# A change to a kernel

A Trainium2 kernel in raw Bass. Each change is traced through the code before it is run; then its result is given, and at the end why.

## The inputs

From the reference program:

~~~python
kernel_name = 'mk_seq_preln_d2_jaxref_r8_f60ef3'
~~~

The reference program's inputs, by name, type and shape:

~~~text
L0_attn_x: float32 [2, 1024, 128]
L0_attn_Wq: float32 [128, 128]
L0_attn_Wkv: float32 [128, 256]
L0_attn_Wo: float32 [128, 128]
L0_ffn_Wg: float32 [128, 16]
L0_ffn_bg: float32 [16]
L0_ffn_W1: float32 [16, 128, 512]
L0_ffn_b1: float32 [16, 512]
L0_ffn_W2: float32 [16, 512, 128]
L0_ffn_b2: float32 [16, 128]
L1_attn_W_in: float32 [128, 256]
L1_attn_conv_x_w: float32 [128, 1, 4]
L1_attn_conv_x_b: float32 [128]
L1_attn_conv_z_w: float32 [128, 1, 4]
L1_attn_conv_z_b: float32 [128]
L1_attn_W_q: float32 [128, 96]
L1_attn_W_k: float32 [128, 96]
L1_attn_W_v: float32 [128, 192]
L1_attn_W_g: float32 [128, 192]
L1_attn_W_gk: float32 [128, 4]
L1_attn_W_b: float32 [128, 4]
L1_attn_b_b: float32 [4]
L1_attn_A_log: float32 [4]
L1_attn_dt_bias: float32 [4]
L1_attn_g_norm_w: float32 [48]
L1_attn_W_so: float32 [192, 128]
L1_attn_W_out: float32 [256, 128]
L1_ffn_W_r: float32 [128, 128]
L1_ffn_W_k: float32 [128, 128]
L1_ffn_W_v: float32 [128, 128]
L1_ffn_mu_r: float32 [128]
L1_ffn_mu_k: float32 [128]
~~~

## The kernel

This version passes the check below. Parts that the changes do not touch are left out, as marked.

~~~python
from contextlib import ExitStack
import concourse.bass as bass
from concourse import mybir
F32 = mybir.dt.float32
BF16 = mybir.dt.bfloat16
I32 = mybir.dt.int32
U32 = mybir.dt.uint32
ALU = mybir.AluOpType
ACT = mybir.ActivationFunctionType
AX = mybir.AxisListType
P = 128
B, S, D = 2, 1024, 128
NT = B * S
NB = NT // P
BPB = S // P
EPS = 1e-5
H, HD = 16, 8
HG = 4
GR = H // HG
NU = B * GR
SCALE = HD ** -0.5
NPART = 3
Q_TERM = [0, 0, 0, 1, 1, 2]
K_TERM = [0, 1, 2, 0, 1, 0]
NTERM = len(Q_TERM)
KROWS = NTERM * HD
KROWS_M = KROWS + NPART
MASK_VAL = -50000.0
TWO_ONES = 1.0 + 0x3F80 / 2 ** 23
E, FF = 16, 512
CAP = -(-NT // E)
FC = FF // P
WSLOT = 4
CH = 32
NC = S // CH
GH, DK, DV = 4, 24, 48
def score_tiles():
    for a in range(HG // 2):
        for qb in range(BPB):
            n = (qb + 1) * P
            for k0 in range(0, n, 512):
                for j in range(2):
                    yield a, j, qb, k0, min(512, n - k0)
def prob_tiles():
    for c in range(S // 512):
        for kb in range(4 * c + 4):
            q0 = max(kb * P, c * 512)
            yield c, kb, q0, (c + 1) * 512 - q0
STILES = list(score_tiles())
PTILES = list(prob_tiles())
NS = len(STILES)
NPT = len(PTILES)
C0T = 4
S_COLS = sum(x[4] for x in STILES)
LEAD = 3072
SLOTS = [(kind, i) for i in range(NPT) for kind in ("p0", "p1", "v0", "v1")]
def v_halves(i):
    c, kb, q0, w = PTILES[i]
    first = q0 - c * 512
    mid = first if kb == 0 else first + (w // 2 + P - 1) // P * P
    return (first, mid), (mid, 512)
def slot_cost(kind, i):
    if kind[0] == "p":
        return 2 * PTILES[i][3] + (2 * P if PTILES[i][2] == PTILES[i][1] * P else 0)
    lo, hi = v_halves((i - 1) % NPT)[int(kind[1])]
    return 4 * (hi - lo)
# ... lines 67 to 81 left out
AHEAD, SENT = score_schedule()
LAST = NS - AHEAD
TURN = {1: SLOTS.index(("v1", 1)), 0: SLOTS.index(("v1", 5))}
SPREAD = {1: SLOTS.index(("p1", 3)), 0: SLOTS.index(("p1", 7))}
PROJECT = SLOTS.index(("v0", 3))
TMAX = min(s for s in range(len(SLOTS)) if SENT[s] >= LAST) + 3
class Count:
    def __init__(self, eng, sem):
        self.eng, self.sem, self.n = eng, sem, 0
    def fence(self, ins):
        self.n += 1
        ins.then_inc(self.sem, 1)
        self.eng.wait_ge(self.sem, self.n)
def program(nc, t):
    ctx = ExitStack()
    with ctx:
        def sb(name, shape, dt, stack=ctx):
            return stack.enter_context(nc.sbuf_tensor(name, shape, dt))
        def sem(name):
            return ctx.enter_context(nc.semaphore(name))
        ps = ctx.enter_context(nc.psum_tensor("ps", [P, 8, 512], F32))
        def bank(i):
            return ps[:, i, :]
        X = sb("X", [P, NB, D], F32)
        XN = sb("XN", [P, NB, D], F32)
        XT = sb("XT", [P, NT], F32)
# ... lines 108 to 112 left out
        ident = sb("ident", [P, P], F32)
        identb = sb("identb", [P, P], BF16)
        ones = sb("ones", [P, P], F32)
        x_tok = t["L0_attn_x"].rearrange("b (k p) d -> p (b k) d", p=P)
# ... lines 117 to 127 left out
        def ln_stats(v, q):
            for j in range(4 * q, 4 * q + 4):
                i = nc.vector.bn_stats(bst[:, j, :], X[:, j, :])
            v.fence(i)
            for j in range(4 * q, 4 * q + 4):
                i = nc.vector.bn_aggr(mv[:, j, :], bst[:, j, :])
            v.fence(i)
            nc.vector.tensor_scalar(ve[:, 4 * q:4 * q + 4], mv[:, 4 * q:4 * q + 4, 1], EPS, None,
                                    ALU.add).then_inc(ln_var, 1)
        def ln_power(pool, k, q):
            pool.wait_ge(ln_var, 4 * k + q + 1)
            nc.gpsimd.tensor_tensor(rstd[:, 4 * q:4 * q + 4], ve[:, 4 * q:4 * q + 4],
                                    neghalf[:, 0:4], ALU.pow).then_inc(ln_rstd, 1)
        def ln_apply(dve, k, q):
            dve.wait_ge(ln_rstd, 4 * k + q + 1)
            if k and q == 0:
                dve.wait_ge(ln_tr, 4 * k)
            for j in range(4 * q, 4 * q + 4):
                i = nc.vector.tensor_scalar(XN[:, j, :], X[:, j, :], mv[:, j, 0:1], rstd[:, j:j + 1],
                                            ALU.subtract, ALU.mult)
            i.then_inc(ln_xn, 1)
        def ln_transpose(pe, k, q, b):
            pe.wait_ge(ln_xn, 4 * k + q + 1)
            for j in range(4):
                i = nc.tensor.transpose(bank(b)[:, j * P:(j + 1) * P], XN[:, 4 * q + j, :], ident[:, :])
            i.then_inc(ln_tr, 1)
        def ln_copy(act, k, q, b):
            act.wait_ge(ln_tr, 4 * k + q + 1)
            nc.scalar.activation(XT[:, 512 * q:512 * q + 512], bank(b), ACT.Copy).then_inc(ln_xt, 1)
# ... lines 157 to 168 left out
        places = nc.dram_tensor("places", [2 * NT, D], F32, kind="Internal").ap()
        answers = nc.dram_tensor("answers", [NT, D], F32, kind="Internal").ap()
# ... lines 171 to 175 left out
        def expert_weights(sp, e):
            if e >= WSLOT:
                sp.wait_ge(b_y, e - WSLOT + 1)
            s = e % WSLOT
            sp.dma_start(W1s[:, s, :], t["L0_ffn_W1"][e]).then_inc(b_w[s], 16)
            sp.dma_start(W2s[:, s, :, :], t["L0_ffn_W2"][e].rearrange("(c p) d -> p c d", p=P)).then_inc(b_w[s], 16)
# ... lines 182 to 202 left out
        QP = sb("QP", [P, NPART, NT], BF16, actx)
        KP = sb("KP", [P, NPART, NT], BF16, actx)
        rem = sb("rem", [P, 3, 512], F32, actx)
        V = sb("V", [P, NB, D], F32, actx)
        QS = sb("QS", [P, GR, HG // 2, S], BF16, actx)
        KS = sb("KS", [P, 2, GR, HG // 2, S], BF16, actx)
        VX = sb("VX", [P, 2, BPB, HG, 32], F32, actx)
        PR = sb("PR", [P, 2, HG, 512], F32, actx)
# ... lines 211 to 214 left out
        MT = sb("MT", [NPART * HG * BPB, 2, P], BF16, actx)
        OT = sb("OT", [P, GR, S], F32, actx)
        RC = sb("RC", [P, 2, 4 * HG], F32, actx)
        Dq = nc.dram_tensor("Dq", [H, NTERM, HD, NT], BF16, kind="Internal").ap()
        Dk = nc.dram_tensor("Dk", [H, NTERM, HD, NT], BF16, kind="Internal").ap()
# ... lines 220 to 247 left out
        SB = (0, 1)
        PVB, MB = 6, 7
        LNB = (7, 6)
        def loads(sp):
            for i in range(4):
                sp.dma_start(X[:, 4 * i:4 * i + 4, :], x_tok[:, 4 * i:4 * i + 4, :]).then_inc(ld_x[i], 16)
            sp.dma_start(Wq[:, :], t["L0_attn_Wq"]).then_inc(ld_w, 16)
            sp.dma_start(Wkv[:, :], t["L0_attn_Wkv"]).then_inc(ld_w, 16)
            sp.wait_ge(a_wz, 1)
            wo = t["L0_attn_Wo"].rearrange("(g e d) n -> e d g n", g=GR, e=HG)
            for e in range(HG):
                sp.dma_start(WoP[32 * e:32 * e + HD, :, :], wo[e]).then_inc(ld_w, 16)
# ... lines 260 to 294 left out
        def max_rows(q, u):
            q.wait_ge(a_mt, u + 1)
            half = NPART * HG // 2 * BPB
            for j in range(2):
                q.dma_start(QS[64 * j + KROWS:64 * j + KROWS_M, u % GR, :, :].rearrange("n a (k p) -> n (a k) p", p=P),
                            MT[half * j:half * j + half, u % 2, :]).then_inc(a_mrow[u % 2], 16)
        def a_pool(pool, c):
# ... lines 302 to 306 left out
            for q in range(4):
                if q == 0:
                    pool.wait_ge(cst, 2)
                ln_power(pool, 0, q)
            c.fence(nc.gpsimd.memset(identb[:, :], 0.0))
            nc.gpsimd.affine_select(out=identb[:, :], in_=identb[:, :], compare_op=ALU.not_equal, fill=1.0,
                                    base=0, pattern=[[-1, P]], channel_multiplier=1).then_inc(cst, 1)
            pool.wait_ge(cst, 3)
# ... lines 315 to 342 left out
        PIECES = [(c, w) for c in range(4) for w in range(2)]
        def a_pe(pe):
            pe.wait_ge(cst, 2)
            for b in range(B):
# ... lines 347 to 352 left out
                for c in (2 * b, 2 * b + 1):
# ... lines 354 to 356 left out
                    for w in range(2):
                        n = 2 * c + w
                        if n >= 4:
                            pe.wait_ge(a_part, n - 3)
                        lhs = Wq[:, :] if w == 0 else Wkv[:, 0:D]
                        nc.tensor.matmul(bank(n % 4), lhs, XT[:, 512 * c:512 * c + 512],
                                         start=True, stop=True).then_inc(a_pps, 1)
            values(pe, 1)
            pe.wait_ge(cst, 7)
# ... lines 366 to 372 left out
            for u in range(NU):
                pe.wait_ge(a_mrow[u % 2], 32 * (u // 2 + 1))
                pe.wait_ge(a_vx, u + 1)
                for s, (kind, i) in enumerate(SLOTS):
                    for k in range(SENT[s - 1] if s else 0, SENT[s]):
                        score_piece(pe, *stream(u, k))
                    n = NPT * u + i - 1
# ... lines 380 to 401 left out
        def values(pe, b):
            for c in (2 * b, 2 * b + 1):
                if c >= 2:
                    pe.wait_ge(a_v, c - 1)
                for j in range(4):
                    i = nc.tensor.matmul(bank(4 + c % 2)[:, j * P:(j + 1) * P],
                                         XT[:, (4 * c + j) * P:(4 * c + j + 1) * P], Wkv[:, D:2 * D],
                                         start=True, stop=True)
                i.then_inc(a_vps, 1)
        def stream(u, k):
            k += AHEAD
            return u + 1 + k // NS, k % NS
        def score_piece(pe, u, i):
# ... lines 415 to 418 left out
            if i == 0:
                pe.wait_ge(a_stk[g], 16 * (4 if u < GR else 10))
            m = u * NS + i
            if m >= 2:
# ... lines 423 to 425 left out
            mm = nc.tensor.matmul(o[:, 0:n], QS[:, g, a, qb * P:(qb + 1) * P], KS[:, j, g, a, k0:k0 + n],
                                  start=True, stop=not diag)
            if diag:
                mm = nc.tensor.matmul(o[:, n - P:n], identb[:, :], maskS[:, :], start=False, stop=True)
            mm.then_inc(a_s, 1)
        def transpose_max(pe, u):
            pe.wait_ge(a_m3, u + 1)
            if u >= 1:
                pe.wait_ge(a_mt, u)
            if u >= 1:
                pe.wait_ge(a_on, 2 * u - 1)
            nc.tensor.transpose(bank(MB).bitcast(BF16)[0:NPART * HG * BPB, 0:P],
                                m3[:, u % 2, :, :, :].rearrange("p j n k -> p (j n k)"), identb[:, :]).then_inc(a_mtp, 1)
        def prob_piece(pe, u, n):
            c, kb, q0, w = PTILES[n // 2]
# ... lines 441 to 445 left out
            for j in range(2):
                mm = nc.tensor.matmul(bank(2 * (n % 2) + j)[:, 0:w], KS[:, j, g, n % 2, kb * P:(kb + 1) * P],
                                      QS[:, g, n % 2, q0:q0 + w], start=True, stop=not diag)
            for j in range(2):
                if diag:
                    mm = nc.tensor.matmul(bank(2 * (n % 2) + j)[:, 0:P], identb[:, :], maskT[:, :],
                                          start=False, stop=True)
            mm.then_inc(a_st, 1)
        def times_v(pe, u, i, half):
# ... lines 455 to 469 left out
        def turn_sums(pe, u, c):
# ... lines 471 to 477 left out
            for j in range(4):
                q0 = c * 512 + j * P
                mm = nc.tensor.matmul(bank(MB)[:, HG * j:HG * j + HG], OT[:, u % GR, q0:q0 + P], selD[:, :],
                                      start=True, stop=True)
            mm.then_inc(a_bc, 1)
        def spread_sums(pe, u, c):
            n = 2 * u + c
            pe.wait_ge(a_rc, n + 1)
            for j in range(4):
                for e in range(HG):
                    r = RC[:, n % 2, HG * j + e:HG * j + e + 1].to_broadcast([P, 32])
                    mm = nc.tensor.matmul(bank(MB)[32 * e:32 * e + 32, j * P:(j + 1) * P], r, ident[:, :],
                                          start=True, stop=True)
            mm.then_inc(a_sp, 1)
        def project_out(pe, b, kb):
            k, j = divmod(kb, 4)
            if j == 0:
                pe.wait_ge(a_on, 8 * (b + 1))
                if k or b:
                    pe.wait_ge(a_x, 2 * b + k)
            for g in range(GR):
                mm = nc.tensor.matmul(bank(MB)[:, j * P:(j + 1) * P], OT[:, g, kb * P:(kb + 1) * P],
                                      WoP[:, g, :], start=g == 0, stop=g == GR - 1)
            if j == 3:
                mm.then_inc(a_y, 1)
# ... lines 503 to 535 left out
        def dst_parts(n):
            c, w = PIECES[n]
            return (QP if w == 0 else KP), slice(512 * c, 512 * c + 512), (SCALE if w == 0 else 1.0)
        def part_hi(act, n):
            dst, cols, s = dst_parts(n)
            act.wait_ge(a_pps, n + 1)
            nc.scalar.activation(dst[:, 0, cols], bank(n % 4), ACT.Copy, scale=s).then_inc(a_hi, 1)
        def part_mid(act, n):
            dst, cols, s = dst_parts(n)
            act.wait_ge(a_rem, n + 1)
            nc.scalar.activation(dst[:, 1, cols], rem[:, n % 3, :], ACT.Copy).then_inc(a_mid, 1)
        def copy_max(act, u):
            act.wait_ge(a_mtp, u + 1)
            if u >= 2:
                act.wait_ge(a_mrow[u % 2], 32 * (u // 2))
            nc.scalar.activation(MT[:, u % 2, :], bank(MB).bitcast(BF16)[0:NPART * HG * BPB, 0:P],
                                 ACT.Copy).then_inc(a_mt, 1)
        def copy_out(act, u, c):
            act.wait_ge(a_pv, NPT * u + (C0T if c == 0 else NPT))
            if u == GR:
                act.wait_ge(a_y, 2)
            nc.scalar.activation(OT[:, u % GR, c * 512:c * 512 + 512], bank(PVB), ACT.Copy).then_inc(a_ot, 1)
# ... lines 558 to 601 left out
        def part_low(dve, n):
            dst, cols, s = dst_parts(n)
            dve.wait_ge(a_mid, n + 1)
            nc.vector.tensor_tensor(dst[:, 2, cols], rem[:, n % 3, :], dst[:, 1, cols],
                                    ALU.subtract).then_inc(a_part, 1)
        def reduce_piece(dve, u, i):
            if u >= NU:
                return
            a, j, qb, k0, n = STILES[i]
            m = u * NS + i
            if i == 0 and u >= 2:
                dve.wait_ge(a_mtp, u - 1)
            dve.wait_ge(a_s, m + 1)
            o = mx0[:, u % 2, j, a, qb:qb + 1] if k0 == 0 else mx1[:, u % 2, j, a, qb - 4:qb - 3]
            nc.vector.tensor_reduce(o, bank(4 + m % 2)[:, 0:n], AX.X, ALU.max).then_inc(a_mx, 1)
        def unit_max(dve, v, u):
            r = u % 2
            dve.wait_ge(a_mx, NS * (u + 1))
            v.fence(nc.vector.tensor_tensor(mx0[:, r, :, :, 4:8], mx0[:, r, :, :, 4:8], mx1[:, r, :, :, :], ALU.max))
            m = mx0[:, r, :, :, :].rearrange("p j a k -> p j (a k)")
            v.fence(nc.vector.tensor_scalar(m3[:, r, :, 0, :], m, -1.0, None, ALU.mult))
            v.fence(nc.vector.scalar_tensor_tensor(mr[:, r, :, :], m, -1.0, m3[:, r, :, 0, :], ALU.mult, ALU.subtract))
            v.fence(nc.vector.tensor_copy(m3[:, r, :, 1, :], mr[:, r, :, :]))
            nc.vector.tensor_tensor(m3[:, r, :, 2, :], mr[:, r, :, :], m3[:, r, :, 1, :], ALU.subtract).then_inc(a_m3, 1)
        def reciprocal(dve, u, c):
            n = 2 * u + c
            dve.wait_ge(a_bc, n + 1)
            nc.vector.reciprocal(RC[:, n % 2, :], bank(MB)[:, 0:4 * HG]).then_inc(a_rc, 1)
        def normalise(dve, u, c):
            n = 2 * u + c
            dve.wait_ge(a_sp, n + 1)
            o = OT[:, u % GR, c * 512:c * 512 + 512]
            nc.vector.tensor_tensor(o, bank(MB), o, ALU.mult).then_inc(a_on, 1)
        def residual(dve, b, k):
            dve.wait_ge(a_y, 2 * b + k + 1)
            x = X[:, 8 * b + 4 * k:8 * b + 4 * k + 4, :].rearrange("p k d -> p (k d)")
            nc.vector.tensor_tensor(x, bank(MB), x, ALU.add).then_inc(a_x, 1)
        actx.close()
        cctx = ExitStack()
        NH = NC // 2 * B
# ... lines 642 to 671 left out
        BT = sb("BT", [P, E, D], F32, bctx)
        BTT = sb("BTT", [P, 2, P], F32, bctx)
        hs = sb("hs", [P, 2, FC, P], F32, bctx)
        YS = sb("YS", [P, E, D], F32, bctx)
        G = sb("G", [P, NB, D], F32, bctx)
# ... lines 677 to 708 left out
        def answers_out(sp, i):
            sp.wait_ge(b_ys, 4 * i + 4)
            sp.dma_start(answers[512 * i:512 * i + 512, :].rearrange("(e p) d -> p e d", p=P),
                         YS[:, 4 * i:4 * i + 4, :]).then_inc(b_ans, 16)
        def b_pool(pool, c):
# ... lines 714 to 718 left out
            nc.gpsimd.iota(iotae[:, :, :], pattern=[[0, NB], [1, E]], base=0, channel_multiplier=0,
                           allow_small_or_imprecise_dtypes=True).then_inc(b_cst, 1)
            nc.gpsimd.iota(itok[:, :], pattern=[[P, NB]], base=NT, channel_multiplier=1,
                           allow_small_or_imprecise_dtypes=True).then_inc(b_cst, 1)
            c.fence(nc.gpsimd.memset(first[:, :, :], 1.0))
            nc.gpsimd.memset(first[:, :, 0:1], 0.0).then_inc(b_cst, 1)
# ... lines 725 to 739 left out
        def b_pe(pe):
# ... lines 741 to 744 left out
            for j in range(NB):
                if j % 4 == 0:
                    pe.wait_ge(ln_xt, 4 + j // 4 + 1)
                o = bank(2)[:, j * E:(j + 1) * E]
                mm = nc.tensor.matmul(o, XT[:, j * P:(j + 1) * P], Wg[:, :], start=True, stop=True)
            mm.then_inc(b_lg, 1)
            pe.wait_ge(b_oh, 1)
            pe.wait_ge(b_cst, 2)
            ohf = oh[:, :, :].rearrange("p k e -> p (k e)")
            nc.tensor.matmul(bank(3)[:, 0:NB * E], trib[:, :], ohf, start=True, stop=True)
            nc.tensor.matmul(bank(4)[:, 0:NB * E], oneb[:, :], ohf, start=True, stop=True).then_inc(b_cnt, 1)
            expert_turn(pe, 0)
            for e in range(E):
# ... lines 758 to 761 left out
                if e >= 2:
                    pe.wait_ge(b_ra, e - 1)
                    pe.wait_ge(b_rv, e - 1)
                else:
                    pe.wait_ge(b_idx, 1)
                    pe.wait_ge(b_b1, 2)
                for f in range(FC):
                    mm = nc.tensor.matmul(hidden(e, f),
                                          W1s[:, e % WSLOT, f * P:(f + 1) * P], BTT[:, e % 2, :],
                                          start=True, stop=True)
                mm.then_inc(b_h, 1)
                if e >= 1:
                    expert_answer(pe, e - 1)
            expert_answer(pe, E - 1)
        def hidden(e, f):
            return bank((2, 6)[e % 2] + f // 2)[:, f % 2 * P:(f % 2 + 1) * P]
        def expert_turn(pe, e):
            pe.wait_ge(b_ld[e // 4], 16)
            if e >= 2:
                pe.wait_ge(b_tt, e - 1)
            elif e == 0:
                pe.wait_ge(ln_xt, 8)
            nc.tensor.transpose(bank(e % 2)[:, 0:P], BT[:, e, :], ident[:, :]).then_inc(b_t, 1)
        def expert_answer(pe, e):
            pe.wait_ge(b_ra, e + 1)
            pe.wait_ge(b_rv, e + 1)
            if e >= 2:
                pe.wait_ge(b_ys, e - 1)
            o = bank(4 + e % 2)[:, 0:D]
            for f in range(FC):
                nc.tensor.matmul(o, hs[:, e % 2, f, :], W2s[:, e % WSLOT, f, :], start=f == 0, stop=False)
            nc.tensor.matmul(o, ones[0:1, :], b2r[:, e, :], start=False, stop=True).then_inc(b_y, 1)
        def b_act(act):
            for q in range(4):
# ... lines 796 to 817 left out
        def expert_copy(act, e):
            act.wait_ge(b_t, e + 1)
            if e >= 2:
                act.wait_ge(b_h, e - 1)
            nc.scalar.activation(BTT[:, e % 2, :], bank(e % 2)[:, 0:P], ACT.Copy).then_inc(b_tt, 1)
        def answer_copy(act, e):
            act.wait_ge(b_y, e + 1)
            nc.scalar.activation(YS[:, e, :], bank(4 + e % 2)[:, 0:D], ACT.Copy).then_inc(b_ys, 1)
# ... lines 826 to 834 left out
            def over(x):
                return x.unsqueeze(2).to_broadcast([P, NB, E])
# ... lines 837 to 883 left out
        HT = S // 2
        HC = NC // 2
        NPJ = 2 * DK + 2 * DV + 2
        PJG = 3
        NG = -(-NH // PJG)
        RW = DV + 32
        RG = 512 // RW
        NR = -(-NH // RG)
        LP_ = 1
        KQ = W1s[:, :, :].rearrange("p a b -> p (a b)").rearrange("p (n c) -> p n c", c=64)
        XS = W2s[:, :, :, :].rearrange("p a b c -> p (a b c)")
        ZS = XN[:, :, :].rearrange("p k d -> p (k d)")
        KN = XT[:, 0:NH * 32].rearrange("p (n k) -> p n k", k=32)
        QN = XT[:, NH * 32:2 * NH * 32].rearrange("p (n k) -> p n k", k=32)
        XC = sb("XC", [P, B, S + 3], F32, cctx)
        ZC = sb("ZC", [P, B, S + 3], F32, cctx)
        PJ = sb("PJ", [P, NH, NPJ], F32, cctx)
# ... lines 901 to 905 left out
        R = sb("R", [P, NH, RW], F32, cctx)
# ... lines 907 to 909 left out
        YT = ZC[:, :, 0:HT]
        Sx = sb("Sx", [P, B, 2, DV], F32, cctx)
        Win = sb("Win", [P, 2 * D], F32, cctx)
        WC = sb("WC", [P, GH, NPJ], F32, cctx)
        wgb = sb("wgb", [P, 2, GH], F32, cctx)
        WS = sb("WS", [P, 2, D], F32, cctx)
# ... lines 916 to 969 left out
        c_clr = sem("c_clr")
        c_x = [sem(f"c_x{b}") for b in range(B)]
        c_u = [sem(f"c_u{b}") for b in range(B)]
        c_sp = [sem(f"c_sp{b}") for b in range(B)]
        c_s = [sem(f"c_s{b}") for b in range(B)]
        c_o = [sem(f"c_o{b}") for b in range(B)]
        c_oe = sem("c_oe")
        c_gg = sem("c_gg")
        c_gw = sem("c_gw")
        c_os = sem("c_os")
        c_or = sem("c_or")
        c_ot = sem("c_ot")
        c_y = sem("c_y")
        c_ye = sem("c_ye")
        c_f = sem("c_f")
        c_fx = sem("c_fx")
        def band(h):
            return slice(32 * h, 32 * h + 32)
        def half_cols(b, hf):
            return slice(b * S + hf * HT, b * S + hf * HT + HT)
        def rowwise(x, w):
            return x.unsqueeze(2).to_broadcast([x.shape[0], NH, w])
        def c_loads(sp):
            sp.wait_ge(b_x, NB)
            sp.wait_ge(c_wz, 1)
            T = lambda n: t["L1_attn_" + n]
            jobs = [(Win[:, :], T("W_in"))]
            at = 0
            for name, w in (("W_q", DK), ("W_k", DK), ("W_v", DV), ("W_g", DV)):
                jobs.append((WC[:, :, at:at + w], T(name).rearrange("p (h k) -> p h k", h=GH)))
                at += w
            jobs += [(wgb[:, 0, :], T("W_gk")), (wgb[:, 1, :], T("W_b"))]
            wso = T("W_so")
            for h in range(GH):
                jobs.append((WS[32 * h:32 * h + 32, 0, :], wso[DV * h:DV * h + 32, :]))
                jobs.append((WS[32 * h:32 * h + DV - 32, 1, :], wso[DV * h + 32:DV * h + DV, :]))
                for i, name in enumerate(("A_log", "dt_bias", "b_b")):
                    jobs.append((par[band(h), i:i + 1],
                                 T(name)[h:h + 1].rearrange("(a b) -> a b", a=1).to_broadcast([32, 1])))
            jobs.append((Wou[:, :, :], T("W_out").rearrange("(a p) n -> p a n", p=P)))
            for i, name in enumerate(("x", "z")):
                jobs.append((cw[:, i, :], T(f"conv_{name}_w").rearrange("p a j -> p (a j)")))
                jobs.append((cb[:, i:i + 1], T(f"conv_{name}_b").rearrange("(p a) -> p a", a=1)))
            jobs.append((gn[:, :], T("g_norm_w").rearrange("(a v) -> a v", a=1).to_broadcast([P, DV])))
            for dst, src in jobs:
                sp.dma_start(dst, src).then_inc(c_ld, 16)
        C_LD = 16 * (1 + 6 + 5 * GH + 1 + 4 + 1)
        def c_pool(pool, c):
            pool.wait_ge(b_x, NB)
            pool.wait_ge(c_z, 5)
            nc.gpsimd.memset(WS[:, :, :], 0.0).then_inc(c_wz, 1)
            for q in range(4):
                ln_power(pool, 2, q)
            for x in (XC, ZC):
                nc.gpsimd.memset(x[:, :, 0:1], 0.0).then_inc(c_pad, 1)
                nc.gpsimd.memset(x[:, :, S + 1:S + 3], 0.0).then_inc(c_pad, 1)
            nc.gpsimd.memset(tri[:, :], 1.0)
            c.fence(nc.gpsimd.memset(blk[:, :], 1.0))
            b4 = lambda x: x[:, :].rearrange("p (h r) -> p h r", h=GH)
            c.fence(nc.gpsimd.affine_select(out=b4(blk), in_=b4(blk), compare_op=ALU.is_ge, fill=0.0, base=0,
                                            pattern=[[-32, GH], [0, 32]], channel_multiplier=1))
            nc.gpsimd.affine_select(out=b4(blk), in_=b4(blk), compare_op=ALU.is_ge, fill=0.0, base=31,
                                    pattern=[[32, GH], [0, 32]], channel_multiplier=-1).then_inc(c_cst, 1)
            c.fence(nc.gpsimd.affine_select(out=tri[:, :], in_=tri[:, :], compare_op=ALU.is_ge, fill=0.0, base=0,
                                            pattern=[[1, P]], channel_multiplier=-1))
            nc.gpsimd.affine_select(out=b4(tri), in_=b4(tri), compare_op=ALU.is_ge, fill=0.0, base=0,
                                    pattern=[[-32, GH], [0, 32]], channel_multiplier=1).then_inc(c_cst, 1)
            c.fence(nc.gpsimd.memset(dmask[:, :], 0.0))
            for h in range(GH):
                c.fence(nc.gpsimd.affine_select(out=dmask[band(h), :], in_=dmask[band(h), :], compare_op=ALU.is_ge,
                                                fill=-1e30, base=0, pattern=[[-1, 32]], channel_multiplier=1))
            c.fence(nc.gpsimd.memset(Os[:, :, DV:64], 0.0))
            c.fence(nc.gpsimd.memset(R[:, :, DV + DK:RW], 0.0))
            nc.gpsimd.memset(Sx[:, :, :, :], 0.0).then_inc(c_clr, 1)
            for hf in range(2):
                if hf == 0:
                    pool.wait_ge(c_xce, 8)
                    nc.gpsimd.memset(KN[:, :, DK:32], 0.0).then_inc(c_clr, 1)
                    nc.gpsimd.memset(QN[:, :, DK:32], 0.0).then_inc(c_clr, 1)
                if hf:
                    pool.wait_ge(c_tt, 1)
                c.fence(nc.gpsimd.memset(Mp[:, :, :], 0.0))
                nc.gpsimd.memset(Mp[:, :, :].rearrange("p t s -> p (t s)")[:, 0:32 * 32:33], 1.0).then_inc(c_mi, 1)
                pool.wait_ge(c_kq, hf + 1)
                if hf == 0:
                    pool.wait_ge(c_z, 5)
                else:
                    pool.wait_ge(c_w, NR)
                pool.wait_ge(c_mi, hf + 1)
                for h in (2, 3):
                    nc.gpsimd.tensor_copy(KTx[band(h), :, 32 * h:32 * h + 32], KQ[band(h), :, 0:32]).then_inc(c_kx, 1)
                    pool.wait_ge(c_kx, 2 * hf + h - 1)
                pool.wait_ge(c_n, hf + 1)
                pool.wait_ge(c_ge, hf + 1)
                pool.wait_ge(c_be, hf + 1)
                if hf:
                    for b in range(B):
                        pool.wait_ge(c_o[b], HC)
                    pool.wait_ge(c_os, 1)
                nc.gpsimd.tensor_tensor(QN[:, :, 0:DK], QN[:, :, 0:DK], rowwise(sm[:, 5, :], DK), ALU.mult
                                        ).then_inc(c_qg, 1)
                nc.gpsimd.tensor_tensor(R[:, :, 0:DV], PJ[:, :, 2 * DK:2 * DK + DV], rowwise(sm[:, 8, :], DV),
                                        ALU.mult).then_inc(c_r, 1)
                nc.gpsimd.tensor_tensor(R[:, :, DV:DV + DK], KN[:, :, 0:DK], rowwise(sm[:, 9, :], DK),
                                        ALU.mult).then_inc(c_r, 1)
                pool.wait_ge(c_r, 2 * hf + 2)
                for h in range(GH):
                    i = nc.gpsimd.tensor_tensor(KDx[band(h), :, 32 * h:32 * h + DK], KN[band(h), :, 0:DK],
                                                rowwise(sm[band(h), 6, :], DK), ALU.mult)
                    i.then_inc(c_kd, 1)
                    pool.wait_ge(c_kd, GH * hf + h + 1)
                pool.wait_ge(c_gg, hf + 1)
                nc.gpsimd.tensor_tensor(PJ[:, :, 2 * DK + DV:2 * DK + 2 * DV], PJ[:, :, 2 * DK + DV:2 * DK + 2 * DV],
                                        gn[:, :].unsqueeze(1).to_broadcast([P, NH, DV]), ALU.mult).then_inc(c_gw, 1)
        def c_pe(pe):
            for q in range(4):
                ln_transpose(pe, 2, q, (0, 1, 2, 3)[q])
            pe.wait_ge(c_ld, C_LD)
            pe.wait_ge(b_ys, E)
            for q in range(4):
                pe.wait_ge(ln_xt, 8 + q + 1)
                for w in range(2):
                    n = 2 * q + w
                    if n >= 4:
                        pe.wait_ge(c_xce, n - 3)
                    nc.tensor.matmul(bank(4 + n % 4), Win[:, w * D:(w + 1) * D], XT[:, 512 * q:512 * q + 512],
                                     start=True, stop=True).then_inc(c_xc, 1)
            for hf in range(2):
                pe.wait_ge(c_xs, 2)
                pe.wait_ge(c_wc, 1)
                for g in range(NG):
                    m = hf * NG + g
                    if m >= 2:
                        pe.wait_ge(c_pje, m - 1)
                    if hf == 1 and g == 0:
                        pe.wait_ge(c_oe, 4)
                    for i in range(min(PJG, NH - PJG * g)):
                        n = PJG * g + i
                        b, c = divmod(n, HC)
                        c0 = b * S + hf * HT + CH * c
                        for h in range(GH):
                            mm = nc.tensor.matmul(bank(m % 2)[band(h), i * NPJ:(i + 1) * NPJ], XS[:, c0:c0 + CH],
                                                  WC[:, h, :], start=True, stop=True)
                    mm.then_inc(c_pj, 1)
                pe.wait_ge(c_gk, hf + 1)
                pe.wait_ge(c_cst, 2)
                if hf == 1:
                    pe.wait_ge(c_oe, 4)
                nc.tensor.matmul(bank(6)[:, 0:NH], tri[:, :], sm[:, 2, :], start=True, stop=True)
                nc.tensor.matmul(bank(6)[:, NH:2 * NH], blk[:, :], sm[:, 2, :], start=True, stop=True).then_inc(c_gc, 1)
                pe.wait_ge(c_kx, 2 * hf + 2)
                pe.wait_ge(c_kxa, 2 * hf + 2)
                if hf == 1:
                    pe.wait_ge(c_fx, 2)
                    pe.wait_ge(c_ye, 2)
                for n in range(NH):
                    mm = nc.tensor.matmul(bank(2 + n // 8)[:, n % 8 * 64:(n % 8 + 1) * 64], KTx[:, n, :], KQ[:, n, :],
                                          start=True, stop=True)
                    if n % 8 == 7:
                        mm.then_inc(c_gr, 1)
                if hf == 0:
                    pe.wait_ge(c_dg, 1)
                    pe.wait_ge(c_xce, 8)
                    pe.wait_ge(c_gs, 1)
                    for q in range(4):
                        b, o = divmod(512 * q, S)
                        if q >= 1:
                            pe.wait_ge(c_zs, q)
                        for j in range(4):
                            mm = nc.tensor.matmul(bank(7), dgw[:, j, :], ZC[:, b, o + j:o + j + 512],
                                                  start=j == 0, stop=j == 3)
                        mm.then_inc(c_zp, 1)
                pe.wait_ge(c_tt, hf + 1)
                pe.wait_ge(c_r, 2 * hf + 2)
                for g in range(NR):
                    m = hf * NR + g
                    if g == 0:
                        pe.wait_ge(c_pje, NG * (hf + 1))
                    if m >= 2:
                        pe.wait_ge(c_we, m - 1)
                    for i in range(min(RG, NH - RG * g)):
                        n = RG * g + i
                        mm = nc.tensor.matmul(bank(g % 2)[:, i * RW:(i + 1) * RW], KTx[:, n, :], R[:, n, :],
                                              start=True, stop=True)
                    mm.then_inc(c_w, 1)
                pe.wait_ge(c_w2, hf + 1)
                pe.wait_ge(c_kd, GH * (hf + 1))
                pe.wait_ge(c_qx, hf + 1)
                pe.wait_ge(c_clr, 1)
                pe.wait_ge(c_we, NR * (hf + 1))
                pe.wait_ge(c_zs, 4)
                pe.wait_ge(c_at, hf + 1)
                for c in range(HC):
                    k = hf * HC + c
                    for b in range(B):
                        if k:
                            pe.wait_ge(c_s[b], k)
                        nc.tensor.matmul(bank(2 + b)[:, 0:DV], W2x[:, b * HC + c, :], Sx[:, b, k % 2, :],
                                         start=True, stop=True).then_inc(c_x[b], 1)
                    for b in range(B):
                        n = b * HC + c
                        pe.wait_ge(c_u[b], k + 1)
                        nc.tensor.matmul(bank(4 + b)[:, 0:DV], KDx[:, n, :], Wd[:, n, 0:DV],
                                         start=True, stop=True).then_inc(c_sp[b], 1)
                        o = bank((6 if c < 8 else 0) + b)[:, c % 8 * DV:(c % 8 + 1) * DV]
                        nc.tensor.matmul(o, QGx[:, n, :], Sx[:, b, k % 2, :], start=True, stop=False)
                        nc.tensor.matmul(o, ATx[:, n, :], Wd[:, n, 0:DV], start=False, stop=True).then_inc(c_o[b], 1)
                pe.wait_ge(c_ot, hf + 1)
                for b in range(B):
                    pe.wait_ge(c_s[b], HC * (hf + 1))
                    pe.wait_ge(c_oe, 4 * hf + 4)
                    for j, x in enumerate((OT0, OT1)):
                        mm = nc.tensor.matmul(bank(2 + b), WS[:, j, :],
                                              x[:, b * HC:(b + 1) * HC, :].rearrange("p n t -> p (n t)"),
                                              start=j == 0, stop=j == 1)
                    mm.then_inc(c_y, 1)
                for b in range(B):
                    pe.wait_ge(c_ye, 2 * hf + b + 1)
                    for j in range(4):
                        o = bank(4 + b)[:, j * P:(j + 1) * P]
                        c0 = b * S + hf * HT + j * P
                        nc.tensor.matmul(o, YT[:, b, j * P:(j + 1) * P], Wou[:, 0, :], start=True, stop=False)
                        mm = nc.tensor.matmul(o, ZS[:, c0:c0 + P], Wou[:, 1, :], start=False, stop=True)
                    mm.then_inc(c_f, 1)
        def c_act(act, ca):
            act.wait_ge(c_ld, C_LD)
            for q in range(4):
                if q == 0:
                    act.wait_ge(b_lg, 1)
                ln_copy(act, 2, q, (0, 1, 2, 3)[q])
            for n in range(8):
                q, w = divmod(n, 2)
                b, o = divmod(512 * q, S)
                act.wait_ge(c_xc, n + 1)
                nc.scalar.activation((XC, ZC)[w][:, b, 1 + o:1 + o + 512], bank(4 + n % 4), ACT.Copy).then_inc(c_xce, 1)
            for b in range(B):
                act.wait_ge(c_cv, b + 1)
                nc.scalar.activation(XS[:, b * S:(b + 1) * S], XS[:, b * S:(b + 1) * S], ACT.Silu).then_inc(c_xs, 1)
            for hf in range(2):
                if hf:
                    act.wait_ge(c_gw, 1)
                for g in range(NG):
                    m = hf * NG + g
                    w = min(PJG, NH - PJG * g)
                    act.wait_ge(c_pj, m + 1)
                    if hf and g == 0:
                        act.wait_ge(c_ot, 1)
                    nc.scalar.activation(PJ[:, PJG * g:PJG * g + w, :].rearrange("p n c -> p (n c)"),
                                         bank(m % 2)[:, 0:w * NPJ], ACT.Copy).then_inc(c_pje, 1)
                act.wait_ge(c_zz, hf + 1)
                nc.scalar.activation(sm[:, 10, :], sm[:, 1, :], ACT.Exp, scale=-1.0)
                nc.scalar.activation(sm[:, 13, 0:1], par[:, 0:1], ACT.Exp)
                ca.fence(nc.scalar.activation(sm[:, 3, :], sm[:, 3, :], ACT.Exp, scale=-1.0))
                nc.scalar.activation(sm[:, 4, :], sm[:, 3, :], ACT.Ln, bias=1.0).then_inc(c_ga, 1)
                act.wait_ge(c_ss, hf + 1)
                ca.fence(nc.scalar.activation(rs[:, :, :], ss[:, :, :], ACT.Ln))
                nc.scalar.activation(rs[:, :, :], rs[:, :, :], ACT.Exp, scale=-0.5).then_inc(c_rs, 1)
                act.wait_ge(c_kq, hf + 1)
                if hf == 0:
                    act.wait_ge(c_z, 5)
                else:
                    act.wait_ge(c_w, NR)
                for h in (0, 1):
                    nc.scalar.activation(KTx[band(h), :, 32 * h:32 * h + 32], KQ[band(h), :, 0:32],
                                         ACT.Copy).then_inc(c_kxa, 1)
                act.wait_ge(c_gs, hf + 1)
                nc.scalar.activation(sm[:, 5:8, :], gsum[:, :, :], ACT.Exp
                                     ).then_inc(c_ge, 1)
                act.wait_ge(c_dd, hf + 1)
                nc.scalar.activation(Ed[:, :, :], Ed[:, :, :], ACT.Exp).then_inc(c_ed, 1)
                act.wait_ge(c_pje, NG * (hf + 1))
                g0 = 2 * DK + DV
                nc.scalar.activation(PJ[:, :, g0:g0 + DV], PJ[:, :, g0:g0 + DV], ACT.Silu).then_inc(c_gg, 1)
                if hf == 0:
                    for q in range(4):
                        act.wait_ge(c_zp, q + 1)
                        nc.scalar.activation(ZS[:, 512 * q:512 * q + 512], bank(7), ACT.Silu,
                                             bias=cb[:, 1:2]).then_inc(c_zs, 1)
                for g in range(NR):
                    m = hf * NR + g
                    w = min(RG, NH - RG * g)
                    act.wait_ge(c_w, m + 1)
                    nc.scalar.activation(Wd[:, RG * g:RG * g + w, :].rearrange("p n c -> p (n c)"),
                                         bank(g % 2)[:, 0:w * RW], ACT.Copy).then_inc(c_we, 1)
                for g in range(2):
                    for b in range(B):
                        act.wait_ge(c_o[b], hf * HC + 8 * g + 8)
                        n = b * HC + 8 * g
                        nc.scalar.activation(Os[:, n:n + 8, 0:DV],
                                             bank((6 if g == 0 else 0) + b)[:, 0:8 * DV].rearrange(
                                                 "p (n v) -> p n v", v=DV), ACT.Copy).then_inc(c_oe, 1)
                act.wait_ge(c_os, hf + 1)
                ca.fence(nc.scalar.activation(sm[:, 12, :], sm[:, 11, :], ACT.Ln))
                nc.scalar.activation(sm[:, 12, :], sm[:, 12, :], ACT.Exp, scale=-0.5).then_inc(c_or, 1)
                for b in range(B):
                    act.wait_ge(c_y, 2 * hf + b + 1)
                    if hf:
                        act.wait_ge(c_f, b + 1)
                    nc.scalar.activation(YT[:, b, :], bank(2 + b), ACT.Copy).then_inc(c_ye, 1)
        def newton(v, y, x, w):
            v.fence(nc.vector.tensor_tensor(w, y, y, ALU.mult))
            v.fence(nc.vector.tensor_tensor(w, w, x, ALU.mult))
            v.fence(nc.vector.tensor_scalar(w, w, -0.5, 1.5, ALU.mult, ALU.add))
            v.fence(nc.vector.tensor_tensor(y, y, w, ALU.mult))
        def c_dve(dve, v):
            dve.wait_ge(b_x, NB)
            for q in range(4):
                ln_stats(v, q)
            for q in range(4):
                ln_apply(dve, 2, q)
            dve.wait_ge(c_ld, C_LD)
            nc.vector.tensor_copy(WC[:, :, NPJ - 2:NPJ], wgb[:, :, :].rearrange("p w h -> p h w")).then_inc(c_wc, 1)
            for j in range(4):
                i = nc.vector.tensor_scalar(dgw[:, j, :], ident[:, :], cw[:, 1, j:j + 1], None, ALU.mult)
            i.then_inc(c_dg, 1)
            dve.wait_ge(c_pad, 4)
            for b in range(B):
                dve.wait_ge(c_xce, 4 * b + 3)
                y = XS[:, b * S:(b + 1) * S]
                v.fence(nc.vector.tensor_scalar(y, XC[:, b, 0:S], cw[:, 0, 0:1], cb[:, 0:1], ALU.mult, ALU.add))
                for j in range(1, 4):
                    i = nc.vector.scalar_tensor_tensor(y, XC[:, b, j:j + S], cw[:, 0, j:j + 1], y, ALU.mult, ALU.add)
                    if j < 3:
                        v.fence(i)
                i.then_inc(c_cv, 1)
            for hf in range(2):
                dve.wait_ge(c_pje, NG * (hf + 1))
                if hf:
                    dve.wait_ge(c_or, 1)
                nc.vector.tensor_scalar(sm[:, 1, :], PJ[:, :, NPJ - 1], par[:, 2:3], None, ALU.add)
                v.fence(nc.vector.tensor_scalar(sm[:, 0, :], PJ[:, :, NPJ - 2], par[:, 1:2], None, ALU.add))
                nc.vector.scalar_tensor_tensor(sm[:, 3, :], sm[:, 0, :], -1.0, sm[:, 0, :], ALU.mult, ALU.max
                                               ).then_inc(c_zz, 1)
                if hf:
                    dve.wait_ge(c_w, NR)
                sq = R[:, :, 0:2 * DK]
                v.fence(nc.vector.tensor_tensor(sq, PJ[:, :, 0:2 * DK], PJ[:, :, 0:2 * DK], ALU.mult))
                v.fence(nc.vector.tensor_reduce(ss[:, :, :], sq.rearrange("p n (a k) -> p n a k", k=DK), AX.X, ALU.add))
                nc.vector.tensor_scalar(ss[:, :, :], ss[:, :, :], 1e-6, None, ALU.add).then_inc(c_ss, 1)
                dve.wait_ge(c_ga, hf + 1)
                v.fence(nc.vector.tensor_scalar(sm[:, 14, :], sm[:, 0, :], 0.0, None, ALU.max))
                v.fence(nc.vector.tensor_tensor(sm[:, 14, :], sm[:, 14, :], sm[:, 4, :], ALU.add))
                nc.vector.tensor_scalar(sm[:, 2, :], sm[:, 14, :], sm[:, 13, 0:1], -1.0, ALU.mult, ALU.mult
                                        ).then_inc(c_gk, 1)
                v.fence(nc.vector.tensor_scalar(sm[:, 15, :], sm[:, 10, :], 1.0, None, ALU.add))
                v.fence(nc.vector.reciprocal(sm[:, 8, :], sm[:, 15, :]))
                dve.wait_ge(c_rs, hf + 1)
                if hf == 0:
                    dve.wait_ge(c_clr, 3)
                newton(v, rs, ss, sm[:, 14:16, :].rearrange("p a n -> p (a n)").rearrange("p (n a) -> p n a", a=2))
                nc.vector.tensor_tensor(KN[:, :, 0:DK], PJ[:, :, DK:2 * DK], rowwise(rs[:, :, 1], DK), ALU.mult)
                v.fence(nc.vector.tensor_tensor(QN[:, :, 0:DK], PJ[:, :, 0:DK], rowwise(rs[:, :, 0], DK), ALU.mult))
                nc.vector.transpose(KQ[:, :, 0:32], KN[:, :, :]).then_inc(c_n, 1)
                nc.vector.transpose(KQ[:, :, 32:64], QN[:, :, :]).then_inc(c_kq, 1)
                dve.wait_ge(c_gc, hf + 1)
                v.fence(nc.vector.tensor_copy(gsum[:, 0:3:2, :], bank(6)[:, 0:2 * NH].rearrange("p (a n) -> p a n", a=2)))
                nc.vector.tensor_tensor(gsum[:, 1, :], gsum[:, 2, :], gsum[:, 0, :], ALU.subtract).then_inc(c_gs, 1)
                v.fence(nc.vector.transpose(Et[:, :, :], rowwise(gsum[:, 0, :], 32)))
                v.fence(nc.vector.tensor_tensor(Ed[:, :, :], rowwise(gsum[:, 0, :], 32), Et[:, :, :], ALU.subtract))
                nc.vector.tensor_tensor(Ed[:, :, :], Ed[:, :, :], dmask[:, :].unsqueeze(1).to_broadcast([P, NH, 32]),
                                        ALU.add).then_inc(c_dd, 1)
                dve.wait_ge(c_ge, hf + 1)
                nc.vector.tensor_tensor(sm[:, 9, :], sm[:, 8, :], sm[:, 5, :], ALU.mult).then_inc(c_be, 1)
                dve.wait_ge(c_ed, hf + 1)
                v.fence(nc.vector.transpose(Et[:, :, :], Ed[:, :, :]))
                v.fence(nc.vector.scalar_tensor_tensor(Ed[:, :, :], Ed[:, :, :], -1.0, rowwise(sm[:, 8, :], 32),
                                                       ALU.mult, ALU.mult))
                gram = ps[:, 2:6, :].rearrange("p b (n c) -> p (b n) c", c=64)
                for g in range(4):
                    dve.wait_ge(c_gr, 4 * hf + g + 1)
                    n = slice(8 * g, 8 * g + 8)
                    i = nc.vector.tensor_tensor(Lc[:, n, :], gram[:, n, 0:32], Ed[:, n, :], ALU.mult)
                v.fence(i)
                v.fence(nc.vector.transpose(Lp[:, :, :], Lc[:, :, :].rearrange("p n s -> p s n")))
                dve.wait_ge(c_mi, hf + 1)
                for s in range(CH - 1):
                    r, w = CH - 1 - s, s + 1
                    m = mt[:, 0:r * w].rearrange("p (t j) -> p t j", j=w)
                    v.fence(nc.vector.tensor_tensor(m, Lp[:, s, s + 1:CH].unsqueeze(2).to_broadcast([P, r, w]),
                                                    Mp[:, s, 0:w].unsqueeze(1).to_broadcast([P, r, w]), ALU.mult))
                    v.fence(nc.vector.tensor_tensor(Mp[:, s + 1:CH, 0:w], Mp[:, s + 1:CH, 0:w], m, ALU.add))
                for h in range(GH):
                    i = nc.vector.transpose(KTx[band(h), :, 32 * h:32 * h + 32].rearrange("p n t -> p t n"),
                                            Mp[band(h), :, :])
                i.then_inc(c_tt, 1)
                for h in range(GH):
                    i = nc.vector.tensor_tensor(ATx[band(h), :, 32 * h:32 * h + 32], gram[band(h), :, 32:64],
                                                Et[band(h), :, :], ALU.mult)
                i.then_inc(c_at, 1)
                dve.wait_ge(c_qg, hf + 1)
                for h in range(GH):
                    i = nc.vector.transpose(QGx[band(h), :, 32 * h:32 * h + 32], QN[band(h), :, :])
                i.then_inc(c_qx, 1)
                dve.wait_ge(c_we, NR * (hf + 1))
                for h in range(GH):
                    i = nc.vector.transpose(W2x[band(h), :, 32 * h:32 * h + 32], Wd[band(h), :, DV:RW])
                i.then_inc(c_w2, 1)
                for c in range(HC):
                    k = hf * HC + c
                    for b in range(B):
                        n = b * HC + c
                        dve.wait_ge(c_x[b], k + 1)
                        nc.vector.tensor_tensor(Wd[:, n, 0:DV], Wd[:, n, 0:DV], bank(2 + b)[:, 0:DV],
                                                ALU.subtract).then_inc(c_u[b], 1)
                    for b in range(B):
                        n = b * HC + c
                        dve.wait_ge(c_sp[b], k + 1)
                        if k >= 1:
                            dve.wait_ge(c_o[b], k)
                            dve.wait_ge(c_s[b], k)
# ... lines 1380 to 1401 left out
        WT = sb("WT", [P, 3, D], F32)
        XP = sb("XP", [P, B, 1 + S], F32)
        XPW = sb("XPW", [P, 2, 2, 512], F32)
        XM = sb("XM", [P, 2, NT], F32)
        KA = sb("KA", [P, NT], F32)
        SG = sb("SG", [P, NB, D], F32)
# ... lines 1408 to 1420 left out
        def d_sync(sp):
            for q in range(4):
                sp.wait_ge(d_x, q + 1)
                sp.dma_start(out_tok[:, 4 * q:4 * q + 4, :], X[:, 4 * q:4 * q + 4, :]).then_inc(s_out, 16)
            sp.wait_ge(s_out, 64)
        def d_pool(pool):
            pool.wait_ge(c_fx, 4)
            nc.gpsimd.memset(XP[:, :, 0:1], 0.0).then_inc(d_pad, 1)
            for q in range(4):
                ln_power(pool, 3, q)
        def d_pe(pe):
# ... lines 1432 to 1439 left out
            for q in range(5):
                if q < 4:
                    cols = slice(512 * q, 512 * q + 512)
                    pe.wait_ge(d_mx, 2 * q + 1)
                    for j in range(4):
                        c0 = 512 * q + j * P
                        mm = nc.tensor.matmul(bank(q)[:, j * P:(j + 1) * P], XM[:, 0, c0:c0 + P], WT[:, 0, :],
                                              start=True, stop=True)
                    mm.then_inc(d_r, 1)
                    pe.wait_ge(d_mx, 2 * q + 2)
                    if q >= 2:
                        pe.wait_ge(d_ka, q - 1)
                    nc.tensor.matmul(bank(4 + q % 2), WT[:, 1, :], XM[:, 1, cols], start=True, stop=True).then_inc(d_k, 1)
                if q >= 1:
                    pe.wait_ge(d_ka, q)
                    if q >= 3:
                        pe.wait_ge(d_g, q - 2)
                    for j in range(4):
                        c0 = 512 * (q - 1) + j * P
                        mm = nc.tensor.matmul(bank(6 + (q - 1) % 2)[:, j * P:(j + 1) * P], KA[:, c0:c0 + P],
                                              WT[:, 2, :], start=True, stop=True)
                    mm.then_inc(d_v, 1)
        def d_act(act):
# ... lines 1463 to 1514 left out
        def _(sp):
            loads(sp)
            a_sync(sp)
            b_sync(sp)
            c_loads(sp)
            d_sync(sp)
        @block.gpsimd
        def _(pool):
            c = Count(pool, s_pool)
            a_pool(pool, c)
            b_pool(pool, c)
            c_pool(pool, c)
            d_pool(pool)
        @block.scalar
        def _(act):
            a_act(act)
            b_act(act)
            c_act(act, Count(act, s_act))
            d_act(act)
        @block.tensor
        def _(pe):
            a_pe(pe)
            b_pe(pe)
            c_pe(pe)
            d_pe(pe)
        @block.vector
        def _(dve):
            v = Count(dve, s_dve)
            a_dve(dve, v)
            b_dve(dve, v)
            c_dve(dve, v)
            d_dve(dve, v)
def kernel(**inputs):
# ... lines 1548 to 1553 left out
    for name in inputs:
        a = _np.ascontiguousarray(inputs[name])
        arrays[f"in_{name}_dram"] = a
        tensors[name] = nc.dram_tensor(f"in_{name}_dram", a.shape, _mybir.dt.from_np(a.dtype),
                                       kind="ExternalInput").ap()
    tensors["out"] = nc.dram_tensor("out_0_dram", (B, S, D), _mybir.dt.float32, kind="ExternalOutput").ap()
# ... lines 1560 to 1563 left out
~~~

## The check

Each version is built for the chip and then run in the instruction-level simulator with its race detector on. The run must end, and the outputs must be finite and agree with the reference within bounds. A version can fail by a data race, a semaphore race, a deadlock, NaN or inf, wrong values, a read of memory that it has not written, or a refusal by the build. The simulator fills memory that was never written with NaN and refuses most reads of bytes that still belong to an earlier tile.

## Change 1, to the kernel above

~~~diff
--- before.py
+++ after.py
@@ -1152,6 +1152,8 @@
                         mm = nc.tensor.matmul(bank(g % 2)[:, i * RW:(i + 1) * RW], KTx[:, n, :], R[:, n, :],
                                               start=True, stop=True)
                     mm.then_inc(c_w, 1)
+                for i in range(112):
+                    keep_clock(6)
                 pe.wait_ge(c_w2, hf + 1)
                 pe.wait_ge(c_kd, GH * (hf + 1))
                 pe.wait_ge(c_qx, hf + 1)
@@ -1166,6 +1168,8 @@
                             pe.wait_ge(c_s[b], k)
                         nc.tensor.matmul(bank(2 + b)[:, 0:DV], W2x[:, b * HC + c, :], Sx[:, b, k % 2, :],
                                          start=True, stop=True).then_inc(c_x[b], 1)
+                    for i in range(6):
+                        keep_clock(6 if c < 8 else 0)
                     for b in range(B):
                         n = b * HC + c
                         pe.wait_ge(c_u[b], k + 1)
@@ -1174,6 +1178,9 @@
                         o = bank((6 if c < 8 else 0) + b)[:, c % 8 * DV:(c % 8 + 1) * DV]
                         nc.tensor.matmul(o, QGx[:, n, :], Sx[:, b, k % 2, :], start=True, stop=False)
                         nc.tensor.matmul(o, ATx[:, n, :], Wd[:, n, 0:DV], start=False, stop=True).then_inc(c_o[b], 1)
+                    if c < HC - 1:
+                        for i in range(6):
+                            keep_clock(6 if c < 7 else 0)
                 pe.wait_ge(c_ot, hf + 1)
                 for b in range(B):
                     pe.wait_ge(c_s[b], HC * (hf + 1))
@@ -1191,6 +1198,8 @@
                         nc.tensor.matmul(o, YT[:, b, j * P:(j + 1) * P], Wou[:, 0, :], start=True, stop=False)
                         mm = nc.tensor.matmul(o, ZS[:, c0:c0 + P], Wou[:, 1, :], start=False, stop=True)
                     mm.then_inc(c_f, 1)
+        def keep_clock(b):
+            nc.tensor.matmul(bank(b)[:, 8 * DV:512], identb[:, :], identb[:, :], start=True, stop=True)
         def c_act(act, ca):
             act.wait_ge(c_ld, C_LD)
             for q in range(4):
~~~

### Trace

1. The diff, hunk by hunk.
 - Hunk 1: after the R loop, 112 calls `keep_clock(6)`, before `pe.wait_ge(c_w2, hf + 1)`.
 - Hunk 2: in the chunk loop, six calls after the W2x matmuls, on bank 6 for c < 8 and bank 0 otherwise.
 - Hunk 3: six calls after the o matmuls for c = 0..14, on bank 6 for c < 7 and bank 0 otherwise.
 - Hunk 4: defines `keep_clock`, one matmul of `identb` by `identb` into `bank(b)[:, 8 * DV:512]`, start and stop both True. No semaphore changes.

2. Operands and name. DV = 48, so 8 * DV = 384 and the output is [128, 128] fp32, columns 384 to 511 of one bank. identb is [128, 128] BF16, so K, M and N are all 128. The Trainium skill's PSUM page allows a matmul output inside one 2 KiB bank. `keep_clock` is bound in `program` before the block functions call `c_pe`, so the closure resolves. Its loops reuse `i`, which nothing later reads from an outer scope, and leave `mm` alone: each `mm.then_inc` follows its own matmul.

3. Is identb live and written? `identb = sb("identb", [P, P], BF16)` takes the default stack `ctx`, so `actx.close()` does not free it. Pool fills it with memset and affine_select, incrementing cst; PE passes `pe.wait_ge(cst, 7)` early in a_pe and already reads it in the diagonal score matmuls. No printed later line writes it. Closed.

4. Sizes: NC = 32, HC = 16, NH = 32, RG = 512 // 80 = 6, NR = 6, PJG = 3, NG = 11.

5. Hunk 1, hf = 0: does anyone still read bank 6? Its earlier readers in `c_act` and `c_dve` are the ACT copies of c_xc (n = 2, 6), and the DVE gsum copy `bank(6)[:, 0:2 * NH]`. PE has passed `c_xce >= 8` in the hf = 0 block. The gsum copy is fenced on DVE well before the transposes that raise c_tt, and PE waits `c_tt, hf + 1` before the R loop. So both readers are finished. ACT's Wd copies may still be running, but they read banks 0 and 1; the conv copies read bank 7. Distinct banks do not collide.

6. Hunk 1, hf = 1: the new reader is the Os copy of bank 6 from hf = 0. PE passed `c_oe >= 4` before the gc matmuls, and that count needs all four Os copies. The second gsum copy is covered by `c_tt >= 2`. No reader remains.

7. Hunks 2 and 3 against the Os copies. ACT reads bank 6 once `c_o[0] >= 16 * hf + 8`, which the ATx matmul of c = 7 raises.
 - c = 0: both sets target bank 6 with c_o[0] at 0, then 1. No read possible.
 - c = 7: the set before the o matmuls hits bank 6 with c_o[0] = 7; the set after has `6 if c < 7 else 0`, so bank 0. The handover is one step early, exactly where needed.
 - c = 8: bank 0, while ACT may be reading bank 6 and then 7.
 - c = 15: the first set hits bank 0 with c_o[0] = 15, below the 16 that ACT needs; the last set is skipped by `c < HC - 1`.
 For hf = 1 the counts are 16 higher with the same margins.

8. Of the other readers of bank 0, the Wd copies end before `pe.wait_ge(c_we, NR * (hf + 1))`, that is 6 then 12, which stands before the chunk loop. PJ copies end by `c_pje` 11 and 22. Printed DVE reads in the loop are on banks 2 and 3. Part of c_dve is left out, so its further reads cannot be seen here; the sp outputs are in banks 4 and 5.

9. Does start=True spoil an accumulation? It clears the bits of all of bank 6 or 0, but not data. Each o pair, QGx with start=True and ATx with start=False, is issued adjacently for one b, with no keep_clock between. MATMULs complete in program order, so the pair is closed before the bits are cleared. Finished o columns end at 8 * 48 = 384, disjoint from the new write, and keep their data. The QGx of the next chunk already clears the same bits.

10. Later overwrite: PJ at hf = 1 writes up to 3 * 146 = 438 columns of bank 0, over keep_clock's leftovers, with start=True on the same in-order engine, and ACT reads only after c_pj. Nothing reads the identity product.

11. No new waits, so no cycle can form; the added work only delays PE.

12. Forecast: the riskiest access is the c = 7 to 8 handover between bank 6 and ACT's copy, closed by `keep_clock(6 if c < 7 else 0)`; the end is closed by `if c < HC - 1`. The version should pass.

Verdict before the run: it passes the check (chance of passing: 95 in 100).

### Result

The version passed the check.

## Why change 1 passed

A near version failed with a data race:

~~~text
PsumBankConflict: PSUM bank conflict (core 0): Activation READ(ps) and the earlier PE WRITE(ps) both use PSUM bank 6, partitions 0-31, and nothing orders them: the earlier instruction is PE instruction #3053 and engine Activation is only synchronized with PE instructions through #3044.
Prior Instruction I-5824 :  PE Matmult out=[dt.float32@ps_set+3456:[[4096, 128], [1, 128]]] in=[dt.bfloat16@identb_set:[[128, 128], [1, 128]], dt.bfloat16@identb_set:[[128, 128], [1, 128]]] start_tensor_calc=True stop_tensor_calc=True tile_size=(128, 128) tile_position=(0, 0) 
[cut]
~~~

From that version to this one:

~~~diff
--- before.py
+++ after.py
@@ -1179,6 +1179,7 @@
                         nc.tensor.matmul(o, QGx[:, n, :], Sx[:, b, k % 2, :], start=True, stop=False)
                         nc.tensor.matmul(o, ATx[:, n, :], Wd[:, n, 0:DV], start=False, stop=True).then_inc(c_o[b], 1)
-                    for i in range(6):
-                        keep_clock(6 if c < 8 else 0)
+                    if c < HC - 1:
+                        for i in range(6):
+                            keep_clock(6 if c < 7 else 0)
                 pe.wait_ge(c_ot, hf + 1)
                 for b in range(B):
~~~

The easiest place to break was the set of `keep_clock` calls after the `o` matmuls. At c = 7 the ATx matmul with `.then_inc(c_o[b], 1)` brings c_o to 8 (24 in the second half). That is what ACT waits for with `hf * HC + 8 * g + 8` before its Os copy reads bank 6. A PE write to bank 6 issued after that increment is unordered with the copy.

`keep_clock(6 if c < 7 else 0)` moves that set to bank 0, whose copies need 16 (or 32). `if c < HC - 1` drops the set after c = 15, when those copies may start.

The near version kept `6 if c < 8` there. Its message names an Activation READ of bank 6 and a PE write at offset 3456 = 6 * 512 + 384, fed by `identb` twice. ACT was synchronized through #3044 and the write is #3053. Nine instructions fit b = 1's three matmuls plus six calls, so the increment is likely b = 0's ATx at c = 7. The near version's bank 0 writes after c = 15 would be the same fault, not run to.

The message and the skill's PSUM page agree that the bank and quadrant decide, so disjoint columns do not protect.

On a chip. No chip run of this version is shown, and a pass in the simulator leaves that open.

The trace in hindsight. The forecast was right. Step 7 decided it, by running the bank choice against c_o at c = 0, 7, 8 and 15; the near run confirms that its c = 7 handover is the fragile point. Steps 5, 6 and 8 closed the other readers they name of banks 6 and 0 with printed waits, and step 9 kept the start=True clears outside the QGx and ATx pairs. The doubt left in step 8, reads in the unprinted part of c_dve, and the reliance of step 3 on `cst` increments partly in left-out a_pool lines, are settled by the pass as far as the simulator checks them.

To carry over. When filler matmuls are added to a PSUM bank that another engine evacuates, find the matmul whose increment releases the reader and check that every filler issued after it targets another bank until that reader is waited for, even if its columns are disjoint.
